# A change to a kernel

A Trainium2 kernel in raw Bass. Each change is traced through the code before it is run; then its result is given, and at the end why.

## The inputs

From the reference program:

~~~python
kernel_name = 'mk_vit_tower_cls_d1_tok_img256_3d28b0'
~~~

The reference program's inputs, by name, type and shape:

~~~text
x: float32 [2, 64, 64, 256]
cls_tok: float32 [1, 1, 256]
L0_tok_qkv_w: float32 [768, 256]
L0_tok_qkv_b: float32 [768]
L0_tok_proj_w: float32 [256, 256]
L0_tok_proj_b: float32 [256]
L0_attn_ke_w1: float32 [256, 256]
L0_attn_ke_b1: float32 [256]
L0_attn_ke_w2: float32 [256, 16]
L0_attn_ke_b2: float32 [16]
L0_attn_qe_w1: float32 [256, 256]
L0_attn_qe_b1: float32 [256]
L0_attn_qe_w2: float32 [256, 16]
L0_attn_qe_b2: float32 [16]
L0_attn_v_w: float32 [256, 256]
L0_attn_v_b: float32 [256]
L0_attn_out_ln_g: float32 [256]
L0_attn_out_ln_b: float32 [256]
L0_attn_out_w: float32 [256, 256]
L0_attn_out_b: float32 [256]
L0_attn_set_weights: float32 [4]
L0_attn_pos_weight: float32 []
L0_attn_gate_w1: float32 [256, 128]
L0_attn_gate_b1: float32 [128]
L0_attn_gate_w2: float32 [128, 1]
L0_attn_gate_b2: float32 [1]
L0_attn_lke_w1: float32 [256, 256]
L0_attn_lke_b1: float32 [256]
L0_attn_lke_w2: float32 [256, 16]
L0_attn_lke_b2: float32 [16]
L0_attn_surprise_scale: float32 []
L0_attn_surprise_bias: float32 []
L0_attn_resonance_scale: float32 []
L0_attn_resonance_threshold: float32 []
L0_attn_ltm_weight: float32 []
L0_attn_pos_freqs: float32 [16]
L0_attn_ltm_binding_mem: complex64 [16, 256]
L0_attn_ltm_count: float32 []
L0_ffn_attention_mask: float32 [8, 1, 1, 4096]
L0_ffn_wr: float32 [256, 1]
L0_ffn_br: float32 [1]
L0_ffn_w1: float32 [256, 1024]
L0_ffn_b1: float32 [1024]
L0_ffn_w2: float32 [1024, 256]
L0_ffn_b2: float32 [256]
~~~

## The kernel

This version passes the check below. Parts that the changes do not touch are left out, as marked.

~~~python
from contextlib import ExitStack
import numpy as np
import concourse.bass as bass
from concourse import mybir
ALU = mybir.AluOpType
ACT = mybir.ActivationFunctionType
AX_X = mybir.AxisListType.X
F32 = mybir.dt.float32
F32R = mybir.dt.float32r
BF16 = mybir.dt.bfloat16
I32 = mybir.dt.int32
P = 128
B, IMG, DIM = 2, 64, 256
KC = DIM // P
# ... lines 15 to 17 left out
NPAIR = B * IMG * IMG // P
UNIT = 4
NUNIT = NPAIR // UNIT
UTOK = UNIT * P
TPB = IMG * IMG // P
CLS = NPAIR
NT = NPAIR + 1
EPS = 1e-5
SCALE = HD ** -0.5
C_ID, C_TRI, C_STRICT, C_ONES = 0, P, 2 * P, 3 * P
C_COS = 4 * P
C_SIN = C_COS + HD
# ... lines 30 to 36 stand in the diff
HI, LO = 0, 1
def high(ap):
    return ap.bitcast(F32)
def parts(f):
    return f(HI), f(LO)
def product(nc, out, lhs, rhs, start, stop):
    nc.tensor.matmul(out, lhs[HI], rhs[HI], start=start, stop=False)
    nc.tensor.matmul(out, lhs[HI], rhs[LO], start=False, stop=False)
    return nc.tensor.matmul(out, lhs[LO], rhs[HI], start=False, stop=stop)
def tokenizer(nc, g, a):
    with ExitStack() as ctx:
        sb = lambda name, shape, dt=F32: ctx.enter_context(nc.sbuf_tensor(name, shape, dt))
        sem = lambda name: ctx.enter_context(nc.semaphore(name))
# ... lines 50 to 82 left out
        const, h, raw = g["const"], g["h"], g["raw"]
        ident = const[:, C_ID:C_ID + P]
# ... lines 85 to 115 left out
        with nc.Block() as block:
            @block.sync
            def _(sp):
# ... lines 119 to 131 left out
            def _(pe):
# ... lines 133 to 197 left out
            def _(dve):
# ... lines 199 to 251 left out
            def _(pool):
# ... lines 253 to 271 left out
            def _(act):
# ... lines 273 to 319 left out
NHID = 7
# ... lines 321 to 324 left out
NCOL = NPH + 1
# ... lines 326 to 330 left out
def normaliser(nc, g, block_name):
    with ExitStack() as ctx:
        sb = lambda name, shape, dt=F32: ctx.enter_context(nc.sbuf_tensor(name + block_name, shape, dt))
        sem = lambda name: ctx.enter_context(nc.semaphore(name + block_name))
        raw, mean, rstd = g["raw"], g["mean"], g["rstd"]
        view = raw[:, :].rearrange("p (t f) -> p t f", f=6)
        dif, var = sb("dif", [P, NT]), sb("var", [P, NT])
        step_done, var_ready, std_ready = sem("ln_step_done"), sem("var_ready"), sem("std_ready")
# ... lines 339 to 354 left out
            def _(act):
                act.wait_ge(var_ready, 1)
                nc.scalar.activation(var[:, :], var[:, :], ACT.Sqrt).then_inc(std_ready, 1)
def encoders(nc, g, a):
    with ExitStack() as ctx:
        sb = lambda name, shape, dt=F32: ctx.enter_context(nc.sbuf_tensor(name, shape, dt))
        sem = lambda name: ctx.enter_context(nc.semaphore(name))
        EU, RING, BUF = 2, 4, 3
        SPLIT = NHID - 1
        UNITS, ETOK = NPAIR // EU, EU * P
        w1, wv, w2 = g["enc_w1"], g["enc_wv"], g["enc_w2"]
        b1 = sb("enc_b1", [P, NHID])
        b2 = sb("enc_b2", [NCOL, 2])
        xn = sb("xn", [P, EU, DIM])
        xn_t = sb("xn_t", [P, 2, KC, ETOK], F32R)
        hid = sb("hid", [P, BUF, ETOK])
        hid_hl = sb("hid_hl", [P, 2, SPLIT, ETOK], F32R)
        ph_t = sb("ph_t", [P, ETOK])
        b_loaded, b2_ready = sem("enc_b_loaded"), sem("b2_ready")
        xn_ready, xt_ready, xt_high, xt_split = sem("xn_ready"), sem("xt_ready"), sem("xt_high"), sem("xt_split")
        hid_ready, gelu_done, hid_high, hid_split = sem("hid_ready"), sem("gelu_done"), sem("hid_high"), sem("hid_split")
# ... lines 376 to 379 left out
        ring = g["bank"][4:8]
        h, V, th, mean, rstd, ident = g["h"], g["V"], g["th"], g["mean"], g["rstd"], g["const"][:, C_ID:C_ID + P]
        ones3, bias3 = g["ones3"], g["bias3"]
        is_cls = lambda u: isinstance(u, int) and u == UNITS
        first = lambda u: isinstance(u, int) and u == 0
        tiles = lambda u: 1 if is_cls(u) else EU
        def tokens(u, ap):
            return ap[:, :].rearrange("p (k n) -> p k n", k=KC)[:, :, 0:tiles(u) * P]
        def order(eng, unit):
            unit(0)
            with eng.Fori(1, UNITS - 1) as u:
                unit(u)
            unit(UNITS - 1)
            unit(UNITS)
        with nc.Block() as block:
            @block.sync
            def _(sp):
                for dst, src in ((b1[:, :], a["enc_b1"]), (b2[:, :], a["enc_b2"])):
                    sp.dma_start(dst, src).then_inc(b_loaded, 16)
# ... lines 399 to 401 left out
                def normalise(u):
                    after(dve, xt_ready, u)
                    for i in range(tiles(u)):
                        t = u * EU + i
                        n = nc.vector.tensor_scalar(xn[:, i, :], h[:, bass.ds(t * DIM, DIM)], mean[:, bass.ds(t, 1)],
                                                    rstd[:, bass.ds(t, 1)], ALU.subtract, ALU.mult)
                    n.then_inc(xn_ready, 1)
                def low_xt(u):
                    dve.wait_ge(xt_high, u + 1)
                    n = tiles(u) * P
                    nc.vector.tensor_tensor(xn_t[:, LO, :, 0:n], tokens(u, ps_t), high(xn_t[:, HI, :, 0:n]), ALU.subtract).then_inc(xt_split, 1)
# ... lines 413 to 444 left out
                def high_xt(u):
                    act.wait_ge(xt_ready, u + 1)
                    after(act, v_ready, u)
                    n = tiles(u) * P
                    nc.scalar.activation(xn_t[:, HI, :, 0:n], tokens(u, ps_t), ACT.Copy).then_inc(xt_high, 1)
# ... lines 450 to 482 left out
            def _(pe):
# ... lines 484 to 496 left out
                def unit(u):
# ... lines 498 to 536 left out
NBIAS = 7 * DIM
def prologue(nc, g, a):
    with ExitStack() as ctx:
        sb = lambda name, shape, dt=F32: ctx.enter_context(nc.sbuf_tensor(name, shape, dt))
        sem = lambda name: ctx.enter_context(nc.semaphore(name))
        row = sb("bias_row", [1, NBIAS])
        parts = sb("bias_parts", [1, 3, NBIAS], BF16)
# ... lines 544 to 550 left out
        shift_ready, wout_loaded, ltm_loaded = sem("shift_ready"), sem("wout_loaded"), sem("ltm_loaded")
        const, scal, sc, wout, st, post, rpos = g["const"], g["scal"], g["sc"], g["wout"], g["st"], g["post"], g["rpos"]
        bias_ready, arguments_ready = sem("bias_ready"), sem("arguments_ready")
        ps = g["bank"][0]
        with nc.Block() as block:
            @block.sync
            def _(sp):
                sp.dma_start(const[:, :], a["const"]).then_inc(loaded, 16)
                sp.dma_start(row[:, :], a["bias"]).then_inc(loaded, 16)
                sp.dma_start(scal[:, :], a["scal"].to_broadcast([P, NSCAL])).then_inc(loaded, 16)
                sp.dma_start(g["h"][:, CLS * DIM:NT * DIM], a["cls"].to_broadcast([P, DIM])).then_inc(loaded, 16)
                sp.dma_start(wout[:, :, :], a["out_w"].rearrange("(k p) n -> p k n", p=P)).then_inc(wout_loaded, 16)
                sp.dma_start(lng[:, :], a["ln_g"]).then_inc(wout_loaded, 16)
                sp.dma_start(lnb[:, :], a["ln_b"]).then_inc(wout_loaded, 16)
                sp.dma_start(ltm[LT:P, :], a["ltm"]).then_inc(ltm_loaded, 16)
                sp.wait_ge(bias_ready, 1)
                sp.dma_start(g["bias3"][:, :], parts[:, :, :]).then_inc(bias_sent, 16)
                sp.wait_ge(bias_sent, 16)
            @block.tensor
            def _(pe):
                pe.wait_ge(wout_loaded, 48)
                pe.wait_ge(loaded, 64)
                for k in range(KC):
                    m = nc.tensor.matmul(ps[0:1, 0:DIM], lnb[:, k:k + 1], wout[:, k, :], start=(k == 0), stop=(k == KC - 1))
                m.then_inc(shift_ready, 1)
            @block.vector
            def _(dve):
                count = [0]
                def done(ins):
                    count[0] += 1
                    ins.then_inc(step_done, 1)
                    dve.wait_ge(step_done, count[0])
# ... lines 583 to 636 left out
            def _(act):
                act.wait_ge(arguments_ready, 1)
                p3 = ph[:, :].rearrange("p (t f) -> p t f", f=PLANES)
                n3 = turns[:, :].rearrange("p (t f) -> p t f", f=PLANES)
                nc.scalar.activation(sc["setw"], sc["setw"], ACT.Exp, accum_out=t[:, 1:2]).then_inc(act_done, 1)
                nc.scalar.activation(sc["posw"], sc["posw"], ACT.Tanh).then_inc(act_done, 1)
                nc.scalar.activation(sc["ltmw"], sc["ltmw"], ACT.Tanh).then_inc(act_done, 1)
                nc.scalar.activation(post[:, 0:TPB, 1, :], p3, ACT.Sin).then_inc(act_done, 1)
                nc.scalar.activation(post[:, 0:TPB, 0, :], n3, ACT.Sin, bias=g["half_pi"][:, :], scale=-1.0).then_inc(act_done, 1)
                nc.scalar.activation(posn[:, :], posn[:, :], ACT.Sqrt).then_inc(act_done, 1)
                nc.scalar.activation(sc["count"], sc["count"], ACT.Sqrt).then_inc(act_done, 1)
def phasors(nc, g):
    with ExitStack() as ctx:
        sb = lambda name, shape, dt=F32: ctx.enter_context(nc.sbuf_tensor(name, shape, dt))
        sem = lambda name: ctx.enter_context(nc.semaphore(name))
        th, trig, wg, gg, sc, const, rpos = g["th"], g["trig"], g["wg"], g["gg"], g["sc"], g["const"], g["rpos"]
# ... lines 653 to 661 left out
        step_done, sums_ready, square_ready, root_ready = sem("ph_step_done"), sem("sums_ready"), sem("square_ready"), sem("root_ready")
        arg_ready, surprise_ready, arg2_ready, gate_ready = sem("arg_ready"), sem("surprise_ready"), sem("arg2_ready"), sem("gate_ready")
        ps_pre, ps_tot = g["bank"][0:2]
        with nc.Block() as block:
            @block.vector
            def _(dve):
                count = [0]
                V = nc.vector
                def done(ins):
                    count[0] += 1
                    ins.then_inc(step_done, 1)
                    dve.wait_ge(step_done, count[0])
# ... lines 674 to 730 left out
            def _(act):
# ... lines 732 to 744 left out
            def _(pe):
                pe.wait_ge(trig_ready, 2)
                for b in range(B):
                    for c in range(2):
                        keys = trig[:, b * TPB:(b + 1) * TPB, c, COL_K:COL_K + JOINT].rearrange("p t f -> p f t")
                        at = (b * 2 + c) * JOINT * TPB
                        for dst, col in ((ps_pre, C_STRICT), (ps_tot, C_ONES)):
                            n = nc.tensor.matmul(dst[:, at:at + JOINT * TPB], const[:, col:col + P], keys, start=True, stop=True)
                n.then_inc(sums_ready, 1)
def retrieval(nc, g):
    with ExitStack() as ctx:
        sb = lambda name, shape, dt=F32: ctx.enter_context(nc.sbuf_tensor(name, shape, dt))
        sem = lambda name: ctx.enter_context(nc.semaphore(name))
        kq, st, post, trig, V, h, raw = g["kq"], g["st"], g["post"], g["trig"], g["V"], g["h"], g["raw"]
        wg, gg, sc, const, wout, ones3, bias3 = g["wg"], g["gg"], g["sc"], g["const"], g["wout"], g["ones3"], g["bias3"]
        ident = const[:, C_ID:C_ID + P]
# ... lines 761 to 763 left out
        ln_raw, ln_agg, ln_std, ln_rstd = sb("ln_raw", [P, 2, 6]), sb("ln_agg", [P, 2, 2]), sb("ln_std", [P, 2]), sb("ln_rstd", [P, 2])
# ... lines 765 to 768 left out
        yt_ready, yt_copied, w_ready, h_done, cls_kept = sem("yt_ready"), sem("yt_copied"), sem("w_ready"), sem("h_done"), sem("cls_kept")
# ... lines 770 to 773 left out
        def order(eng, step):
            for s in range(1 + LAGS):
                step(0, CLS, s, 1, None, s % 4)
            with eng.Fori(0, B) as b:
                for s in range(LAGS):
                    step(1 + b * TPB, b * TPB, s, TPB, b, s % 4)
                with eng.Fori(LAGS // 4, TPB // 4) as r:
                    for i in range(4):
                        step(1 + b * TPB, b * TPB, r * 4 + i, TPB, b, i)
                for s in range(TPB, TPB + LAGS):
                    step(1 + b * TPB, b * TPB, s, TPB, b, s % 4)
        def live(s, lag, n):
            return not isinstance(s, int) or 0 <= s - lag < n
# ... lines 787 to 792 stand in the diff
                    return column.unsqueeze(2).to_broadcast([P, 2, KF // 2])
                def step(n0, t0, s, n, b, q):
                    if live(s, 0, n):
# ... lines 796 to 806 left out
                        nc.gpsimd.tensor_tensor(fq, tile[:, :, COL_Q:COL_Q + KF // 2], wide(gg[:, 0, bass.ds(t, 1)]), ALU.mult).then_inc(query_scaled, 1)
# ... lines 808 to 812 left out
                        nc.gpsimd.tensor_tensor(fq, fq, sc["wtab"].unsqueeze(1).to_broadcast([P, 2, KF // 2]), ALU.mult).then_inc(kq_ready, 1)
                order(pool, step)
            @block.tensor
            def _(pe):
                def step(n0, t0, s, n, b, q):
                    m = q % 2
                    if live(s, 0, n):
# ... lines 820 to 823 left out
                        nc.tensor.transpose(ps_kq[:, P:2 * P], kq[:, q, 1, :], ident).then_inc(kqt_ready, 1)
# ... lines 825 to 863 left out
            def _(act):
                def step(n0, t0, s, n, b, q):
# ... lines 866 to 882 left out
                    if live(s, 3, n):
# ... lines 884 to 886 left out
                        nc.scalar.activation(y_t[:, 1 - m, :, :], ps_yt[:, 0:DIM].rearrange("p (k n) -> p k n", k=KC), ACT.Copy).then_inc(yt_copied, 1)
                order(act, step)
            @block.vector
            def _(dve):
                def step(n0, t0, s, n, b, q):
                    m = q % 2
                    if b is None and s == 0:
                        dve.wait_ge(kq_ready, 1)
                        nc.vector.tensor_copy(kcls[:, :], kq[0:1, 0, 0, :]).then_inc(cls_kept, 1)
                        nc.vector.tensor_copy(vcls[:, :], V[0:1, CLS * DIM:NT * DIM]).then_inc(cls_kept, 1)
                    if live(s, 2, n):
                        no, t = n0 + s - 2, s - 2
                        dve.wait_ge(o_ready, no + 1)
                        nc.vector.bn_stats(ln_raw[:, m, :], ps_o[m][:, 0:DIM]).then_inc(raw_done, 1)
# ... lines 901 to 908 left out
                    if live(s, 3, n):
                        no = n0 + s - 3
                        dve.wait_ge(std_done, no + 1)
                        nc.vector.reciprocal(ln_rstd[:, 1 - m:2 - m], ln_std[:, 1 - m:2 - m]).then_inc(rstd_done, 1)
                        dve.wait_ge(rstd_done, no + 1)
                        after(dve, yt_ready, two_before(no, s - 3))
                        nc.vector.tensor_scalar(y[:, 1 - m, :], ps_o[1 - m][:, 0:DIM], ln_agg[:, 1 - m, 0:1], ln_rstd[:, 1 - m:2 - m],
                                                ALU.subtract, ALU.mult).then_inc(y_ready, 1)
                    if live(s, 2, n):
                        nc.vector.bn_aggr(ln_agg[:, m, :], ln_raw[:, m, :]).then_inc(agg_done, 1)
                    if live(s, 4, n):
                        no, t = n0 + s - 4, t0 + s - 4
                        dve.wait_ge(w_ready, no + 1)
                        tile = h[:, bass.ds(t * DIM, DIM)]
                        nc.vector.tensor_tensor(tile, ps_w[:, 0:DIM], tile, ALU.add).then_inc(h_done, 1)
# ... lines 924 to 942 stand in the diff
        cnt = sb("cnt", [P, B, NCAND])
        key, cand, sign, cut = (sb(n, [P, B, NCAND], I32) for n in ("key", "cand", "sign", "cut"))
        over = sb("over", [P, B, NCAND])
        dig_f, dig_i = sb("dig_f", [P, B]), sb("dig_i", [P, B], I32)
# ... lines 947 to 956 stand in the diff
            def _(sp):
# ... lines 958 to 981 stand in the diff
                    ins.then_inc(step_done, 1)
                    dve.wait_ge(step_done, count[0])
# ... lines 984 to 986 left out
                with dve.Fori(0, NPAIR // SLOTS) as r:
                    for i in range(SLOTS):
                        weigh(r * SLOTS + i, i).then_inc(w_done, 1)
                    dve.wait_ge(w_done, (r + 1) * SLOTS)
# ... lines 991 to 998 left out
                for r in range(ROUNDS):
# ... lines 1000 to 1009 left out
                    V.tensor_reduce(cnt[:, :, :], ge[:, :, :, :], AX_X, ALU.add).then_inc(sums_wanted, 1)
                    dve.wait_ge(sums_ready, r + 1)
# ... lines 1012 to 1020 left out
                thr = prefix[:, :].bitcast(F32).unsqueeze(2).to_broadcast([P, B, COLS])
                V.tensor_tensor(gt[:, :, :], w[:, :, :], thr, ALU.is_gt)
                done(V.tensor_tensor(eq[:, :, :], w[:, :, :], thr, ALU.is_equal))
# ... lines 1024 to 1176 stand in the diff
                            after(act, y_ready, u * HC)
                        if c >= RING:
# ... lines 1179 to 1189 stand in the diff
            def _(pe):
                def turn(u):
# ... lines 1192 to 1202 stand in the diff
                    for c in range(FC):
# ... lines 1204 to 1217 stand in the diff
                            for k in range(FC):
                                if c == 0 and i == 0:
                                    pe.wait_ge(hid_split, u * FC + k + 1)
# ... lines 1221 to 1223 left out
def constants():
# ... lines 1225 to 1238 left out
    c[:, C_HEAD:C_HEAD + 4] = p[:, None] // HD == np.arange(4)
    c[:, C_POS:C_POS + TPB] = 1 + p[:, None] + P * np.arange(TPB)
    seg = np.ones((8, TPB))
# ... lines 1242 to 1247 stand in the diff
        g = {"bank": [ctx.enter_context(nc.psum_tensor(f"bank{i}", [P, 512], F32)) for i in range(8)]}
        g["const"] = sb("const", [P, NCONST])
        g["h"] = sb("h", [P, NT * DIM])
        g["raw"] = sb("raw", [P, NT * 6])
        g["mean"], g["rstd"] = sb("mean", [P, NT]), sb("rstd", [P, NT])
# ... lines 1253 to 1255 left out
        g["sc"] = {}
        for name, n in (("setw", SETS), ("posw", 1), ("rscale", 1), ("rthr", 1), ("count", 1), ("ltmw", 1), ("nthr", 1), ("wtab", KF // 2)):
            g["sc"][name] = scalars[:, at:at + n]
# ... lines 1259 to 1265 stand in the diff
            g["st"] = sm("st", [P, 2, DIM])
            g["post"] = sm("post", [P, TPB + 1, 2, PLANES])
            g["rpos"] = sm("rpos", [P, TPB])
# ... lines 1269 to 1276 left out
                encoders(nc, g, a)
            g["trig"], g["kq"] = sm("trig", [P, NT, 2, NPH]), sm("kq", [P, 4, 2, P])
            phasors(nc, g)
# ... lines 1280 to 1287 stand in the diff
def kernel(**inputs):
    import concourse.bacc as bacc
    from concourse.bass_utils import run_bass_kernel_spmd
# ... lines 1291 to 1293 left out
    w2 = np.zeros((NHID * P, NCOL), np.float32)
# ... lines 1295 to 1300 left out
        w2[at:at + hidden, col:col + n] = i[f"attn_{name}_w2"]
        b2[col:col + n, 0] = i[f"attn_{name}_b2"]
        at += hidden
# ... lines 1304 to 1309 stand in the diff
        "qkv_w": i["tok_qkv_w"].T,
        "proj_w": i["tok_proj_w"].T,
# ... lines 1312 to 1336 left out
~~~

## The check

Each version is built for the chip and then run in the instruction-level simulator with its race detector on. The run must end, and the outputs must be finite and agree with the reference within bounds. A version can fail by a data race, a semaphore race, a deadlock, NaN or inf, wrong values, a read of memory that it has not written, or a refusal by the build. The simulator fills memory that was never written with NaN and refuses most reads of bytes that still belong to an earlier tile.

## Change 1, to the kernel above

~~~diff
--- before.py
+++ after.py
@@ -30,7 +30,16 @@
 C_HEAD = C_SIN + HD
 C_POS = C_HEAD + 4
 C_SEG = C_POS + TPB
+SEQ = IMG * IMG + 1
+ROUTED = SEQ // 2 - 1
+PACK = -(-ROUTED // P)
+COLS = TPB + 1
 NCONST = C_SEG + 8 * TPB
+C_IOTA = 0
+C_HIGH = C_IOTA + P
+C_LOW = C_HIGH + COLS
+C_BASE = C_LOW + COLS
+NPLACE = C_BASE + B * PACK
 def after(eng, sem, value):
     if not isinstance(value, int) or value > 0:
         eng.wait_ge(sem, value)
@@ -787,6 +796,17 @@
         def two_before(no, t):
             return no if isinstance(t, int) and t == 0 else no - 1
         with nc.Block() as block:
+            @block.sync
+            def _(sp):
+                sp.wait_ge(h_done, 1)
+                for b in range(B):
+                    sp.dma_start(g["rows"][b * SEQ:b * SEQ + 1, :], h[0:1, CLS * DIM:NT * DIM]).then_inc(g["rows_stored"], 16)
+                for b in range(B):
+                    with sp.Fori(0, TPB // UNIT) as r:
+                        sp.wait_ge(h_done, 1 + b * TPB + (r + 1) * UNIT)
+                        sp.dma_start(g["rows"][bass.ds(b * SEQ + 1 + r * UTOK, UTOK), :].rearrange("(i p) d -> p i d", p=P),
+                                     h[:, bass.ds((b * TPB + r * UNIT) * DIM, UNIT * DIM)].rearrange("p (i d) -> p i d", d=DIM)
+                                     ).then_inc(g["rows_stored"], 16)
             @block.gpsimd
             def _(pool):
                 def wide(column):
@@ -924,19 +944,18 @@
                         dve.wait_ge(h_done, no + 1)
                         nc.vector.bn_stats(raw[:, bass.ds(t * 6, 6)], tile)
                 order(dve, step)
-ROUTED = (IMG * IMG + 1) // 2 - 1
 FH = 4 * DIM
 FC = FH // P
 DIGIT, ROUNDS = 4, 8
 NCAND = 2 ** DIGIT - 1
-COLS = TPB + 1
-def router(nc, g, a):
+ROW_STORES = B * (TPB // UNIT + 1)
+def router(nc, g, a, out):
     with ExitStack() as ctx:
         sb = lambda name, shape, dt=F32: ctx.enter_context(nc.sbuf_tensor(name, shape, dt))
         sem = lambda name: ctx.enter_context(nc.semaphore(name))
-        h, mean, rstd, sw, const = g["h"], g["mean"], g["rstd"], g["sw"], g["const"]
+        h, mean, rstd, wr, const = g["h"], g["mean"], g["rstd"], g["wr"], g["const"]
         SLOTS = 8
-        wr, prod = sb("wr", [P, DIM + 1]), sb("w_prod", [P, SLOTS, DIM])
+        prod = sb("w_prod", [P, SLOTS, DIM])
         tok_w = sb("tok_w", [P, NT])
         w = sb("w_cols", [P, B, COLS])
         ge = sb("ge", [P, B, NCAND, COLS])
@@ -947,10 +966,22 @@
         prefix = sb("prefix", [P, B], I32)
         gt, eq, rank = sb("gt", [P, B, COLS]), sb("eq", [P, B, COLS]), sb("rank", [P, B, COLS])
         ngt = sb("ngt", [P, B])
+        shift_n = sb("shift_n", [P, NT])
+        base = sb("base", [P, 2, UNIT, DIM])
+        place, digit = sb("place", [P, B, COLS], I32), sb("place_digit", [P, 2, B, COLS], I32)
+        row_of, tile_of = sb("row_of", [P, B, COLS]), sb("tile_of", [P, B, COLS])
+        in_tile = sb("in_tile", [P, B, COLS, PACK])
+        at_row = sb("at_row", [P, B, COLS, P], BF16)
+        found = sb("found", [P, B, COLS, 2, PACK], BF16)
+        place_c = sb("place_c", [P, NPLACE])
+        spot = sb("spot", [P, B, PACK])
+        shift_ready, base_scaled, base_ready, found_ready, idx_ready = sem("r_shift_ready"), sem("base_scaled"), sem("base_ready"), sem("found_ready"), sem("idx_ready")
         step_done, sums_wanted, sums_ready = sem("r_step_done"), sem("sums_wanted"), sem("r_sums_ready")
         w_done, wr_loaded, w_high = sem("w_done"), sem("wr_loaded"), sem("ffn_w_high")
         digits = sb("digits", [P, ROUNDS, NCAND], I32)
-        ps, ps_rank, ps_cols = g["bank"][0:3]
+        ps, ps_rank, ps_cols, ps_idx = g["bank"][0:4]
+        rows = out.rearrange("b t d -> (b t) d")
+        base_stored = g["base_stored"]
         ones, tri = const[:, C_ONES:C_ONES + P], const[:, C_TRI:C_TRI + P]
         with nc.Block() as block:
             @block.sync
@@ -958,24 +989,59 @@
                 sp.dma_start(wr[:, :], a["ffn_wr"].to_broadcast([P, DIM + 1])).then_inc(wr_loaded, 16)
                 sp.dma_start(digits[:, :, :], a["digits"].to_broadcast([P, ROUNDS * NCAND])
                              .rearrange("p (r n) -> p r n", r=ROUNDS)).then_inc(wr_loaded, 16)
+                sp.dma_start(place_c[:, :], a["places"]).then_inc(wr_loaded, 16)
                 sp.dma_start(g["ffn_w1"][:, :, :], a["ffn_w1"].rearrange("(k p) n -> p k n", p=P)).then_inc(wr_loaded, 16)
                 sp.dma_start(g["ffn_w2"][:, :, :], a["ffn_w2"].rearrange("(k p) n -> p k n", p=P)).then_inc(wr_loaded, 16)
                 sp.dma_start(g["ffn_b1"][:, :], a["ffn_b1"]).then_inc(wr_loaded, 16)
-                sp.wait_ge(wr_loaded, 80)
+                for b in range(B):
+                    with sp.Fori(0, TPB // UNIT // 2) as r:
+                        for i in range(2):
+                            sp.wait_ge(base_ready, b * (TPB // UNIT) + r * 2 + i + 1)
+                            sp.dma_start(rows[bass.ds(b * SEQ + 1 + (r * 2 + i) * UTOK, UTOK), :].rearrange("(i p) d -> p i d", p=P),
+                                         base[:, i, :, :]).then_inc(base_stored[i], 16)
+                sp.wait_ge(base_ready, NUNIT + 1)
+                for b in range(B):
+                    sp.dma_start(rows[b * SEQ:b * SEQ + 1, :], base[0:1, 0, 0, :]).then_inc(base_stored[0], 16)
+            def two_at_a_time(eng, unit):
+                unit(0, 0)
+                unit(1, 1)
+                with eng.Fori(1, NUNIT // 2) as r:
+                    unit(r * 2, 0)
+                    unit(r * 2 + 1, 1)
+                unit(NUNIT, 0)
             @block.scalar
             def _(act):
-                act.wait_ge(wr_loaded, 80)
+                act.wait_ge(wr_loaded, 6 * 16)
                 for name in ("ffn_w1", "ffn_w2"):
                     nc.scalar.activation(g[name + "_hl"][:, HI], g[name][:, :, :], ACT.Copy).then_inc(w_high, 1)
+                def normalise(u, m):
+                    if not (isinstance(u, int) and u < 2):
+                        act.wait_ge(base_stored[m], 16 * ((u - m) // 2) if isinstance(u, int) else (u - m) * 8)
+                    for i in range(1 if isinstance(u, int) and u == NUNIT else UNIT):
+                        t = u * UNIT + i
+                        n = nc.scalar.activation(base[:, m, i, :], h[:, bass.ds(t * DIM, DIM)], ACT.Identity,
+                                                 bias=shift_n[:, bass.ds(t, 1)], scale=rstd[:, bass.ds(t, 1)])
+                    n.then_inc(base_scaled, 1)
+                act.wait_ge(shift_ready, 2)
+                two_at_a_time(act, normalise)
             @block.gpsimd
             def _(pool):
+                def add(u, m):
+                    n = 1 if isinstance(u, int) and u == NUNIT else UNIT
+                    pool.wait_ge(base_scaled, u + 1)
+                    x = base[:, m, 0:n, :].rearrange("p i d -> p (i d)")
+                    nc.gpsimd.tensor_tensor(x, x, h[:, bass.ds(u * UNIT * DIM, n * DIM)], ALU.add).then_inc(base_ready, 1)
+                two_at_a_time(pool, add)
                 for i, name in enumerate(("ffn_w1", "ffn_w2")):
                     pool.wait_ge(w_high, i + 1)
                     nc.gpsimd.tensor_tensor(g[name + "_hl"][:, LO], g[name][:, :, :], high(g[name + "_hl"][:, HI]), ALU.subtract)
             @block.vector
             def _(dve):
-                dve.wait_ge(wr_loaded, 80)
                 V = nc.vector
+                V.tensor_tensor(shift_n[:, :], mean[:, :], rstd[:, :], ALU.mult).then_inc(shift_ready, 1)
+                dve.wait_ge(shift_ready, 1)
+                V.tensor_scalar(shift_n[:, :], shift_n[:, :], -1.0, None, ALU.mult).then_inc(shift_ready, 1)
+                dve.wait_ge(wr_loaded, 6 * 16)
                 count = [0]
                 def done(ins):
                     count[0] += 1
@@ -1024,153 +1090,236 @@
                 V.tensor_reduce(ngt[:, :], gt[:, :, :], AX_X, ALU.add).then_inc(sums_wanted, 1)
                 dve.wait_ge(sums_ready, ROUNDS + 1)
                 done(V.tensor_scalar(ngt[:, :], ps[:, 0:B], -1.0, float(ROUTED), ALU.mult, ALU.add))
-                for b in range(B):
-                    n = V.tensor_tensor_scan(rank[:, b, :], ones[:, 0:COLS], ps_cols[:, b * COLS:(b + 1) * COLS], 0.0, ALU.mult, ALU.add)
-                done(n)
-                flat = rank[:, :, :].rearrange("p b t -> p (b t)")
-                done(V.tensor_tensor(flat, flat, ps_cols[:, 0:B * COLS], ALU.subtract))
-                done(V.tensor_tensor(flat, flat, ps_rank[:, 0:B * COLS], ALU.add))
+                def ranks():
+                    for b in range(B):
+                        n = V.tensor_tensor_scan(rank[:, b, :], ones[:, 0:COLS], ps_cols[:, b * COLS:(b + 1) * COLS], 0.0, ALU.mult, ALU.add)
+                    done(n)
+                    flat = rank[:, :, :].rearrange("p b t -> p (b t)")
+                    done(V.tensor_tensor(flat, flat, ps_cols[:, 0:B * COLS], ALU.subtract))
+                    done(V.tensor_tensor(flat, flat, ps_rank[:, 0:B * COLS], ALU.add))
+                ranks()
                 for b in range(B):
                     n = V.tensor_scalar(rank[:, b, :], rank[:, b, :], ngt[:, b:b + 1], None, ALU.is_le)
                 done(n)
                 done(V.tensor_tensor(eq[:, :, :], eq[:, :, :], rank[:, :, :], ALU.mult))
-                done(V.tensor_tensor(gt[:, :, :], gt[:, :, :], eq[:, :, :], ALU.add))
-                V.tensor_tensor(sw[:, 0:NPAIR].rearrange("p (b t) -> p b t", b=B), gt[:, :, 1:COLS], w[:, :, 1:COLS], ALU.mult)
-                V.tensor_tensor(sw[:, NPAIR:NPAIR + B], gt[:, :, 0], w[:, :, 0], ALU.mult)
+                V.tensor_tensor(gt[:, :, :], gt[:, :, :], eq[:, :, :], ALU.add).then_inc(sums_wanted, 1)
+                dve.wait_ge(sums_ready, ROUNDS + 2)
+                ranks()
+                done(V.tensor_tensor(rank[:, :, :], rank[:, :, :], gt[:, :, :], ALU.mult))
+                done(V.tensor_scalar(rank[:, :, :], rank[:, :, :], -1.0, None, ALU.add))
+                done(V.tensor_copy(place[:, :, :], rank[:, :, :]))
+                V.tensor_scalar(digit[:, 0], place[:, :, :], P - 1, None, ALU.bitwise_and)
+                done(V.tensor_scalar(digit[:, 1], place[:, :, :], P.bit_length() - 1, None, ALU.arith_shift_right))
+                V.tensor_copy(row_of[:, :, :], digit[:, 0])
+                done(V.tensor_copy(tile_of[:, :, :], digit[:, 1]))
+                for b in range(B):
+                    n = V.tensor_tensor(in_tile[:, b], tile_of[:, b, :].unsqueeze(2).to_broadcast([P, COLS, PACK]),
+                                        place_c[:, C_IOTA:C_IOTA + PACK].unsqueeze(1).to_broadcast([P, COLS, PACK]), ALU.is_equal)
+                done(n)
+                for b in range(B):
+                    for e, c in enumerate((C_HIGH, C_LOW)):
+                        V.tensor_tensor(found[:, b, :, e, :], in_tile[:, b], place_c[:, c:c + COLS].unsqueeze(2).to_broadcast([P, COLS, PACK]), ALU.mult)
+                    V.tensor_tensor(at_row[:, b], row_of[:, b, :].unsqueeze(2).to_broadcast([P, COLS, P]),
+                                    place_c[:, C_IOTA:C_IOTA + P].unsqueeze(1).to_broadcast([P, COLS, P]), ALU.is_equal).then_inc(found_ready, 1)
+                dve.wait_ge(idx_ready, B)
+                sums = ps_idx[:, 0:B * 2 * PACK].rearrange("p (b e n) -> p b e n", b=B, e=2)
+                done(V.tensor_scalar(spot[:, :, :], sums[:, :, 0, :], float(P), None, ALU.mult))
+                done(V.tensor_tensor(spot[:, :, :], spot[:, :, :], sums[:, :, 1, :], ALU.add))
+                flat = spot[:, :, :].rearrange("p b n -> p (b n)")
+                done(V.tensor_tensor(flat, flat, place_c[:, C_BASE:C_BASE + B * PACK], ALU.add))
+                V.tensor_copy(g["idx"][:, :], flat)
             @block.tensor
             def _(pe):
                 for r in range(ROUNDS):
                     pe.wait_ge(sums_wanted, r + 1)
                     nc.tensor.matmul(ps[:, 0:B * NCAND], ones, cnt[:, :, :].rearrange("p b n -> p (b n)"), start=True, stop=True).then_inc(sums_ready, 1)
                 pe.wait_ge(sums_wanted, ROUNDS + 1)
-                eqs = eq[:, :, :].rearrange("p b t -> p (b t)")
-                nc.tensor.matmul(ps_rank[:, 0:B * COLS], tri, eqs, start=True, stop=True)
-                nc.tensor.matmul(ps_cols[:, 0:B * COLS], ones, eqs, start=True, stop=True)
+                def prefix_sums(marks):
+                    marks = marks[:, :, :].rearrange("p b t -> p (b t)")
+                    nc.tensor.matmul(ps_rank[:, 0:B * COLS], tri, marks, start=True, stop=True)
+                    return nc.tensor.matmul(ps_cols[:, 0:B * COLS], ones, marks, start=True, stop=True)
+                prefix_sums(eq)
                 nc.tensor.matmul(ps[:, 0:B], ones, ngt[:, :], start=True, stop=True).then_inc(sums_ready, 1)
+                pe.wait_ge(sums_wanted, ROUNDS + 2)
+                prefix_sums(gt).then_inc(sums_ready, 1)
+                for b in range(B):
+                    pe.wait_ge(found_ready, b + 1)
+                    for c in range(COLS):
+                        n = nc.tensor.matmul(ps_idx[:, b * 2 * PACK:(b + 1) * 2 * PACK], at_row[:, b, c, :], found[:, b, c, :, :],
+                                             start=(c == 0), stop=(c == COLS - 1))
+                    n.then_inc(idx_ready, 1)
 def feed_forward(nc, g, a, out):
     with ExitStack() as ctx:
         sb = lambda name, shape, dt=F32: ctx.enter_context(nc.sbuf_tensor(name, shape, dt))
         sem = lambda name: ctx.enter_context(nc.semaphore(name))
         RING = 4
-        w1, w2, b1 = g["ffn_w1_hl"], g["ffn_w2_hl"], g["ffn_b1"]
+        UNITS = B * PACK // UNIT
+        w1, w2, b1, wr = g["ffn_w1_hl"], g["ffn_w2_hl"], g["ffn_b1"], g["wr"]
+        hc = sb("f_h", [P, 2, UNIT, DIM])
         xn = sb("f_xn", [P, UNIT, DIM])
         xn_t = sb("f_xn_t", [P, 2, KC, UTOK], F32R)
         hid = sb("f_hid", [P, RING, UTOK])
         hid_hl = sb("f_hid_hl", [P, 2, FC, UTOK], F32R)
         res = sb("f_res", [P, 2, UNIT, DIM])
+        take, put = sb("take", [P, 2, UNIT], I32), sb("put", [P, 2, UNIT], I32)
+        ln_raw, ln_agg, ln_std, ln_rstd = sb("f_raw", [P, UNIT, 6]), sb("f_agg", [P, UNIT, 2]), sb("f_std", [P, UNIT]), sb("f_rstd", [P, UNIT])
+        prod, sw = sb("f_prod", [P, UNIT, DIM]), sb("f_sw", [P, 2, UNIT])
+        take_ready, put_ready, h_cleared = sem("take_ready"), sem("put_ready"), sem("h_cleared")
+        gathered, scattered = [sem("gathered0"), sem("gathered1")], [sem("scattered0"), sem("scattered1")]
+        raw_ready, agg_ready, std_ready, rstd_ready, sums_done, sw_ready = sem("f_raw_ready"), sem("f_agg_ready"), sem("f_std_ready"), sem("f_rstd_ready"), sem("f_sums_done"), sem("f_sw_ready")
         xn_ready, base_done, xt_ready, xt_high, xt_split = sem("f_xn_ready"), sem("f_base_done"), sem("f_xt_ready"), sem("f_xt_high"), sem("f_xt_split")
         hid_ready, gelu_done, hid_high, hid_split = sem("f_hid_ready"), sem("f_gelu_done"), sem("f_hid_high"), sem("f_hid_split")
         y_ready, res_ready = sem("f_y_ready"), sem("f_res_ready")
-        stored = [sem("stored0"), sem("stored1")]
         ps_t0, ps_t1 = g["bank"][0:2]
         ring, ps_y = g["bank"][2:2 + RING], g["bank"][2 + RING:8]
-        h, mean, rstd, sw, ident = g["h"], g["mean"], g["rstd"], g["sw"], g["const"][:, C_ID:C_ID + P]
+        idx, ident = g["idx"], g["const"][:, C_ID:C_ID + P]
         ones3, bias3 = g["ones3"], g["bias3"]
         HC = UNIT // 2
-        is_cls = lambda u: isinstance(u, int) and u == NUNIT
-        tiles = lambda u: 1 if is_cls(u) else UNIT
+        rows = out.rearrange("b t d -> (b t) d")
         first = lambda u: isinstance(u, int) and u == 0
+        exists = lambda u: not isinstance(u, int) or u < UNITS
         def order(eng, unit):
             unit(0, 0)
             unit(1, 1)
-            with eng.Fori(1, NUNIT // 2 - 1) as r:
+            with eng.Fori(1, UNITS // 2 - 1) as r:
                 unit(r * 2, 0)
                 unit(r * 2 + 1, 1)
-            unit(NUNIT - 2, 0)
-            unit(NUNIT - 1, 1)
-            unit(NUNIT, 0)
+            unit(UNITS - 2, 0)
+            unit(UNITS - 1, 1)
+        def dmas(u, m):
+            return 16 * UNIT * ((u - m) // 2) if isinstance(u, int) else (u - m) * (16 * UNIT // 2)
         with nc.Block() as block:
-            @block.sync
-            def _(sp):
-                rows = out.rearrange("b t d -> (b t) d")
-                seq = IMG * IMG + 1
-                for b in range(B):
-                    with sp.Fori(0, NUNIT // B // 2) as r:
-                        for i in range(2):
-                            sp.wait_ge(res_ready, (b * (NUNIT // B) + r * 2 + i + 1) * HC)
-                            sp.dma_start(rows[bass.ds(b * seq + 1 + (r * 2 + i) * UTOK, UTOK), :].rearrange("(i p) d -> p i d", p=P),
-                                         res[:, i, :, :]).then_inc(stored[i], 16)
-                for b in range(B):
-                    sp.wait_ge(res_ready, NUNIT * HC + b + 1)
-                    sp.dma_start(rows[b * seq:b * seq + 1, :], res[0:1, 0, b, :]).then_inc(stored[0], 16)
-                sp.wait_ge(stored[0], 16 * (NUNIT // 2 + B))
-                sp.wait_ge(stored[1], 16 * (NUNIT // 2))
+            @block.gpsimd
+            def _(pool):
+                def gather(u, m):
+                    pool.wait_ge(take_ready, u + 1)
+                    if not (isinstance(u, int) and u < 2):
+                        pool.wait_ge(xn_ready, u - 1)
+                        pool.wait_ge(base_done, u - 1)
+                    for i in range(UNIT):
+                        nc.gpsimd.indirect_dma_start(hc[:, m, i, :], None, g["rows"], bass.IndirectOffsetOnAxis(ap=take[:, m, i:i + 1], axis=0),
+                                                     bounds_check=B * SEQ - 1, oob_is_err=False).then_inc(gathered[m], 16)
+                def add(u, m):
+                    pool.wait_ge(xn_ready, u + 1)
+                    if not (isinstance(u, int) and u < 2):
+                        pool.wait_ge(scattered[m], dmas(u, m))
+                    nc.gpsimd.tensor_tensor(res[:, m, :, :], hc[:, m, :, :], xn[:, :, :], ALU.add).then_inc(base_done, 1)
+                def scatter(u, m):
+                    pool.wait_ge(put_ready, u + 1)
+                    for i in range(UNIT):
+                        if i % 2 == 0:
+                            pool.wait_ge(res_ready, u * HC + i // 2 + 1)
+                        nc.gpsimd.indirect_dma_start(rows, bass.IndirectOffsetOnAxis(ap=put[:, m, i:i + 1], axis=0), res[:, m, i, :], None,
+                                                     bounds_check=B * SEQ - 1, oob_is_err=False).then_inc(scattered[m], 16)
+                def unit(u, m):
+                    if first(u):
+                        pool.wait_ge(g["rows_stored"], 16 * ROW_STORES)
+                        pool.wait_ge(h_cleared, 1)
+                        gather(0, 0)
+                        gather(1, 1)
+                        add(0, 0)
+                    if exists(u + 2):
+                        gather(u + 2, m)
+                    if exists(u + 1):
+                        add(u + 1, 1 - m)
+                    if first(u):
+                        pool.wait_ge(g["base_stored"][0], 16 * (NUNIT // 2 + B))
+                        pool.wait_ge(g["base_stored"][1], 16 * (NUNIT // 2))
+                    scatter(u, m)
+                order(pool, unit)
+                for m in range(2):
+                    pool.wait_ge(scattered[m], 16 * UNIT * (UNITS // 2))
             @block.vector
             def _(dve):
-                def normalise(u):
+                nc.vector.memset(hc[:, :, :, :], 0.0).then_inc(h_cleared, 1)
+                def taken(u, m):
+                    if not (isinstance(u, int) and u < 2):
+                        dve.wait_ge(gathered[m], dmas(u, m))
+                    nc.vector.tensor_copy(take[:, m, :], idx[:, bass.ds(u * UNIT, UNIT)]).then_inc(take_ready, 1)
+                def statistics(u, m):
+                    dve.wait_ge(gathered[m], dmas(u + 2, m))
+                    for i in range(UNIT):
+                        n = nc.vector.bn_stats(ln_raw[:, i, :], hc[:, m, i, :])
+                    n.then_inc(raw_ready, 1)
+                    dve.wait_ge(raw_ready, u + 1)
+                    for i in range(UNIT):
+                        n = nc.vector.bn_aggr(ln_agg[:, i, :], ln_raw[:, i, :])
+                    n.then_inc(agg_ready, 1)
+                def normalise(u, m):
+                    dve.wait_ge(std_ready, u + 1)
+                    nc.vector.reciprocal(ln_rstd[:, :], ln_std[:, :]).then_inc(rstd_ready, 1)
+                    dve.wait_ge(rstd_ready, u + 1)
                     after(dve, xt_ready, u)
                     after(dve, base_done, u)
-                    for i in range(tiles(u)):
-                        t = u * UNIT + i
-                        n = nc.vector.tensor_scalar(xn[:, i, :], h[:, bass.ds(t * DIM, DIM)], mean[:, bass.ds(t, 1)],
-                                                    rstd[:, bass.ds(t, 1)], ALU.subtract, ALU.mult)
+                    for i in range(UNIT):
+                        n = nc.vector.tensor_scalar(xn[:, i, :], hc[:, m, i, :], ln_agg[:, i, 0:1], ln_rstd[:, i:i + 1], ALU.subtract, ALU.mult)
                     n.then_inc(xn_ready, 1)
+                    dve.wait_ge(xn_ready, u + 1)
+                    for i in range(UNIT):
+                        nc.vector.scalar_tensor_tensor(out=prod[:, i, :], in0=xn[:, i, :], scalar=1.0, in1=wr[:, 0:DIM],
+                                                       op0=ALU.mult, op1=ALU.mult, accum_out=sw[:, m, i:i + 1]).then_inc(sums_done, 1)
+                    dve.wait_ge(sums_done, (u + 1) * UNIT)
+                    nc.vector.tensor_scalar(sw[:, m, :], sw[:, m, :], wr[:, DIM:DIM + 1], None, ALU.add).then_inc(sw_ready, 1)
                 def low_xt(u):
                     dve.wait_ge(xt_high, u + 1)
-                    n = tiles(u) * P
                     for k, src in enumerate((ps_t0, ps_t1)):
-                        t = nc.vector.tensor_tensor(xn_t[:, LO, k, 0:n], src[:, 0:n], high(xn_t[:, HI, k, 0:n]), ALU.subtract)
+                        t = nc.vector.tensor_tensor(xn_t[:, LO, k, :], src[:, :], high(xn_t[:, HI, k, :]), ALU.subtract)
                     t.then_inc(xt_split, 1)
                 def low_hid(u, chunks):
-                    n = tiles(u) * P
                     for c in chunks:
                         dve.wait_ge(hid_high, u * FC + c + 1)
-                        nc.vector.tensor_tensor(hid_hl[:, LO, c, 0:n], hid[:, c % RING, 0:n], high(hid_hl[:, HI, c, 0:n]),
+                        nc.vector.tensor_tensor(hid_hl[:, LO, c, :], hid[:, c % RING, :], high(hid_hl[:, HI, c, :]),
                                                 ALU.subtract).then_inc(hid_split, 1)
                 def combine(u, m):
-                    for c in range(1 if is_cls(u) else HC):
+                    if not (isinstance(u, int) and u < 2):
+                        dve.wait_ge(scattered[m], dmas(u, m))
+                    nc.vector.tensor_copy(put[:, m, :], idx[:, bass.ds(u * UNIT, UNIT)]).then_inc(put_ready, 1)
+                    dve.wait_ge(sw_ready, u + 1)
+                    dve.wait_ge(base_done, u + 1)
+                    for c in range(HC):
                         dve.wait_ge(y_ready, u * HC + c + 1)
-                        dve.wait_ge(base_done, u + 1)
-                        if not (isinstance(u, int) and u < 2):
-                            dve.wait_ge(stored[m], 16 * ((u - m) // 2) if isinstance(u, int) else (u - m) * 8)
                         for i in range(2):
-                            t = NPAIR + i if is_cls(u) else u * UNIT + 2 * c + i
-                            src = 0 if is_cls(u) else i
-                            base = h[:, CLS * DIM:NT * DIM] if is_cls(u) else h[:, bass.ds(t * DIM, DIM)]
-                            k = nc.vector.scalar_tensor_tensor(out=res[:, m, 2 * c + i, :], in0=ps_y[c][:, src * DIM:(src + 1) * DIM],
-                                                               scalar=sw[:, bass.ds(t, 1)], in1=base, op0=ALU.mult, op1=ALU.add)
-                            if is_cls(u):
-                                k.then_inc(res_ready, 1)
-                        if not is_cls(u):
-                            k.then_inc(res_ready, 1)
+                            y = res[:, m, 2 * c + i, :]
+                            k = nc.vector.scalar_tensor_tensor(out=y, in0=ps_y[c][:, i * DIM:(i + 1) * DIM],
+                                                               scalar=sw[:, m, 2 * c + i:2 * c + i + 1], in1=y, op0=ALU.mult, op1=ALU.add)
+                        k.then_inc(res_ready, 1)
                 def unit(u, m):
                     if first(u):
-                        normalise(u)
-                        low_xt(u)
+                        taken(0, 0)
+                        taken(1, 1)
+                        statistics(0, 0)
+                        normalise(0, 0)
+                        low_xt(0)
+                    if exists(u + 2):
+                        taken(u + 2, m)
+                    if exists(u + 1):
+                        statistics(u + 1, 1 - m)
                     low_hid(u, range(FC // 2))
-                    if not is_cls(u):
-                        normalise(u + 1)
+                    if exists(u + 1):
+                        normalise(u + 1, 1 - m)
                     low_hid(u, range(FC // 2, FC))
-                    if not is_cls(u):
+                    if exists(u + 1):
                         low_xt(u + 1)
                     combine(u, m)
                 order(dve, unit)
-            @block.gpsimd
-            def _(pool):
-                def unit(u, m):
-                    pool.wait_ge(xn_ready, u + 1)
-                    for i in range(tiles(u)):
-                        tile = h[:, bass.ds((u * UNIT + i) * DIM, DIM)]
-                        n = nc.gpsimd.tensor_tensor(tile, tile, xn[:, i, :], ALU.add)
-                    n.then_inc(base_done, 1)
-                order(pool, unit)
             @block.scalar
             def _(act):
+                def deviation(u):
+                    act.wait_ge(agg_ready, u + 1)
+                    nc.scalar.activation(ln_std[:, :], ln_agg[:, :, 1], ACT.Sqrt, bias=g["eps"][:, :]).then_inc(std_ready, 1)
                 def high_xt(u):
                     act.wait_ge(xt_ready, u + 1)
                     after(act, hid_ready, u * FC)
-                    n = tiles(u) * P
                     for k, src in enumerate((ps_t0, ps_t1)):
-                        t = nc.scalar.activation(xn_t[:, HI, k, 0:n], src[:, 0:n], ACT.Copy)
+                        t = nc.scalar.activation(xn_t[:, HI, k, :], src[:, :], ACT.Copy)
                     t.then_inc(xt_high, 1)
                 def high_hid(u, c):
-                    n = tiles(u) * P
                     act.wait_ge(gelu_done, u * FC + c + 1)
-                    nc.scalar.activation(hid_hl[:, HI, c, 0:n], hid[:, c % RING, 0:n], ACT.Copy).then_inc(hid_high, 1)
+                    nc.scalar.activation(hid_hl[:, HI, c, :], hid[:, c % RING, :], ACT.Copy).then_inc(hid_high, 1)
                 def unit(u, m):
-                    n = tiles(u) * P
                     if first(u):
-                        high_xt(u)
+                        deviation(0)
+                        high_xt(0)
                     for c in range(FC):
                         act.wait_ge(hid_ready, u * FC + c + 1)
                         if c == 1:
@@ -1179,11 +1328,13 @@
                             act.wait_ge(hid_split, u * FC + c + 1 - RING)
                         elif c == 0:
                             after(act, hid_split, u * FC)
-                        nc.scalar.activation(hid[:, c % RING, 0:n], ring[c % RING][:, 0:n], ACT.Gelu_apprx_tanh, bias=b1[:, c:c + 1]).then_inc(gelu_done, 1)
+                        nc.scalar.activation(hid[:, c % RING, :], ring[c % RING][:, :], ACT.Gelu_apprx_tanh, bias=b1[:, c:c + 1]).then_inc(gelu_done, 1)
                         if c:
                             high_hid(u, c - 1)
+                        if c == 1 and exists(u + 1):
+                            deviation(u + 1)
                     high_hid(u, FC - 1)
-                    if not is_cls(u):
+                    if exists(u + 1):
                         high_xt(u + 1)
                 order(act, unit)
             @block.tensor
@@ -1192,11 +1343,10 @@
                     pe.wait_ge(xn_ready, u + 1)
                     after(pe, xt_split, u)
                     for k, dst in enumerate((ps_t0, ps_t1)):
-                        for i in range(tiles(u)):
+                        for i in range(UNIT):
                             t = nc.tensor.transpose(dst[:, i * P:(i + 1) * P], xn[:, i, k * P:(k + 1) * P], ident)
                     t.then_inc(xt_ready, 1)
                 def unit(u, m):
-                    n = tiles(u) * P
                     if first(u):
                         turn(u)
                     pe.wait_ge(xt_split, u + 1)
@@ -1204,14 +1354,14 @@
                         if c >= RING:
                             pe.wait_ge(gelu_done, u * FC + c + 1 - RING)
                         for k in range(KC):
-                            t = product(nc, ring[c % RING][:, 0:n], parts(lambda e: w1[:, e, k, c * P:(c + 1) * P]),
-                                        parts(lambda e: xn_t[:, e, k, 0:n]), k == 0, k == KC - 1)
+                            t = product(nc, ring[c % RING][:, :], parts(lambda e: w1[:, e, k, c * P:(c + 1) * P]),
+                                        parts(lambda e: xn_t[:, e, k, :]), k == 0, k == KC - 1)
                         t.then_inc(hid_ready, 1)
-                    if not is_cls(u):
+                    if exists(u + 1):
                         turn(u + 1)
-                    for c in range(1 if is_cls(u) else HC):
+                    for c in range(HC):
                         after(pe, res_ready, (u - 1) * HC + c + 1)
-                        for i in range(1 if is_cls(u) else 2):
+                        for i in range(2):
                             i0 = (2 * c + i) * P
                             y = ps_y[c][:, i * DIM:(i + 1) * DIM]
                             nc.tensor.matmul(y, ones3[:, :], bias3[:, 6 * DIM:7 * DIM], start=True, stop=False)
@@ -1242,6 +1392,16 @@
     seg[:, 0] = 0
     c[:, C_SEG:] = seg.reshape(1, -1)
     return c
+def places():
+    c = np.zeros((P, NPLACE), np.float32)
+    p = np.arange(P)
+    c[:, C_IOTA:C_HIGH] = p
+    c[:, C_HIGH + 1:C_LOW] = np.arange(TPB)
+    c[:, C_LOW + 1:C_BASE] = 1 + p[:, None]
+    slot = p[:, None] + P * np.arange(PACK)
+    for b in range(B):
+        c[:, C_BASE + b * PACK:C_BASE + (b + 1) * PACK] = b * SEQ + (slot >= ROUTED) * B * SEQ
+    return c
 def program(nc, a, out):
     with ExitStack() as ctx:
         sb = lambda name, shape, dt=F32: ctx.enter_context(nc.sbuf_tensor(name, shape, dt))
@@ -1259,7 +1419,10 @@
             at += n
         g["ones3"], g["bias3"] = sb("ones3", [3, P], BF16), sb("bias3", [3, NBIAS], BF16)
         g["half_pi"], g["eps"] = sb("half_pi", [P, 1]), sb("eps", [P, 1])
-        g["sw"] = sb("sw", [P, NPAIR + B])
+        g["rows"] = nc.dram_tensor("rows", [B * SEQ, DIM], F32, kind="Internal").ap()
+        g["idx"] = sb("idx", [P, B * PACK], I32)
+        g["rows_stored"] = ctx.enter_context(nc.semaphore("rows_stored"))
+        g["base_stored"] = [ctx.enter_context(nc.semaphore(f"base_stored{i}")) for i in range(2)]
         with ExitStack() as mid:
             sm = lambda name, shape, dt=F32: mid.enter_context(nc.sbuf_tensor(name, shape, dt))
             g["wout"] = sm("wout", [P, KC, DIM])
@@ -1280,8 +1443,9 @@
             retrieval(nc, g)
         normaliser(nc, g, "_2")
         g["ffn_w1"], g["ffn_w2"], g["ffn_b1"] = sb("ffn_w1", [P, KC, FH]), sb("ffn_w2", [P, FC, DIM]), sb("ffn_b1", [P, FC])
+        g["wr"] = sb("wr", [P, DIM + 1])
         g["ffn_w1_hl"], g["ffn_w2_hl"] = sb("ffn_w1_hl", [P, 2, KC, FH], F32R), sb("ffn_w2_hl", [P, 2, FC, DIM], F32R)
-        router(nc, g, a)
+        router(nc, g, a, out)
         feed_forward(nc, g, a, out)
 def columns(v):
     return v.reshape(-1, P).T
@@ -1304,6 +1468,7 @@
     digits = (np.arange(1, NCAND + 1, dtype=np.int64)[None, :] << (DIGIT * (ROUNDS - 1 - np.arange(ROUNDS)))[:, None])
     arrays = {
         "const": constants(),
+        "places": places(),
         "digits": digits.astype(np.uint32).view(np.int32).reshape(1, -1),
         "x_t": i["x"].reshape(B, IMG // w, w, IMG // w, w, DIM).transpose(5, 0, 1, 3, 2, 4).reshape(DIM, NUNIT, UTOK),
         "cls": i["cls_tok"].reshape(1, DIM),
~~~

### Trace

**Step 1. Hunks in order.**
- Constants: SEQ=4097, ROUTED=2047, PACK=16, COLS=33, NPLACE=226.
- `retrieval`: a new SP stream stores `h` to DRAM `rows`, incrementing `rows_stored`.
- `router`: `wr` becomes `g["wr"]`. New buffers include `shift_n`, `base`, `place`, `at_row`, `found`, `place_c` and `spot`. Bank 3 becomes `ps_idx`. SP, ACT and Pool write h + norm(h) to `out` through `base`; DVE and PE compute `g["idx"]`.
- `feed_forward`: indirect gather into `hc`, LayerNorm, FFN, scatter from `res`; 8 units in 2 slots.
- `places()`, `program`, `arrays`: the table, `rows`, `idx` and the shared semaphores.

**Step 2. Row stores.** Is the total right? Two CLS stores plus 2×8 units give 18; `ROW_STORES = B * (TPB // UNIT + 1)` = 18. The wait for b=1, r=7 is 1+32+32 = 65, the last `h_done`. The tile is final at `h_done`: `bn_stats` only reads it afterwards, and the printed router and feed_forward no longer write `h`. The only printed wait is for the full total, so mixed DMA completions cannot satisfy it early.

**Step 3. Router loads and shift.** `wr_loaded` receives six DMAs (wr, digits, places, w1, w2, b1) = 96 = `6 * 16`. `shift_n` is written, waited at 1, negated, then ACT waits at 2. Identity gives rstd·h − mean·rstd. Each buffer has its writer before its reader.

**Step 4. The `base` ring.** Pool raises `base_ready` to u+1; SP waits b·8+2r+i+1, which matches. ACT re-enters slot m at u=2 on 16·1, at u=8 on 64, at u=16 (slot 0) on 128. For u=15 in slot 1 the wait is 16·7 = 112. Reuse inside the router is therefore ordered. The last stores, u=15 from slot 1 and the two CLS rows from `base[0:1, 0, 0, :]`, have no wait in the router. Question left open for Step 8: who observes them before `base` is released?

**Step 5. Index arithmetic.** Inclusive rank times `gt`, minus 1, gives 0..2046 or −1. The −1 has tile digit −1, matching none of 0..15. `found` carries high ≤31 and low ≤128, exact in BF16. The matmul sums to 128·t+1+p, CLS to 0, plus b·4097. Slot 2047 gets at least 8194, above the bound 8193, and is skipped; the memset of `hc` covers its first read. Groups b=0 and b=1 share bank 3 but run one after the other; the Trainium skill's PSUM page says the second `first_mm` clears bits, not data. DVE reads after `idx_ready` reaches 2. `ps_rank` and `ps_cols` are rewritten only after `sums_wanted` 10, behind the `done` of the first `ranks()`.

**Step 6. feed_forward counts.** `dmas(2,0)` = 64 is the four gathers of unit 0. In the loop, `statistics(u+1, 1-m)` at u=2 waits (3+2−1)·32 = 128, the second use of slot 1: correct. Last: unit 7 waits dmas(9,1) = 256. `gather(u)` waits for normalisation and add of u−2. `add(u)` and `combine(u)` wait for the scatter of u−2. `put` and `take` are guarded by the same totals. Final scattered totals are 16·4·4 = 256.

**Step 7. Deadlock.** Unit 0: Pool gathers 0 and 1, then add(0) needs `xn_ready` 1, which needs ACT `deviation(0)`, which needs `agg_ready` 1; DVE supplies that from gather 0. ACT `deviation(1)` at c=1 needs gather 1, already issued. A middle unit u: `statistics(u+1)` needs `gather(u+1)`, issued in Pool unit u−1 before its scatter. PE `turn(u+1)` needs `normalise(u+1)`, which needs `add(u)`, also in Pool unit u−1. Unit 7 takes none of the `exists` branches. No cycle. `sw`, `ln_std` and `ln_agg` reuse is ordered by `std_ready`, `agg_ready` and DVE's own waits on `raw_ready` and `xn_ready`.

**Step 8. The open question: lifetime of `base`.** `base` belongs to the router's own `ExitStack`, so its bytes are free when `router` returns. `feed_forward` allocates from the same point. Offsets per partition in the router: prod 8192, tok_w 260, w 264, ge 3960, cnt/key/cand/sign/cut/over 720, dig 16, prefix 8, gt/eq/rank 792, ngt 8, shift_n 260: `base` starts near 14480 and ends near 22672; slot 1 starts near 18576. In feed_forward: hc 0–8192, xn to 12288, xn_t to 20480, hid to 28672. With such stacking, the CLS row (about 14480–15504) lies in the HI part of `xn_t`, and slot 1 lies across the LO part and `hid`.

Which wait orders the new writes after the old DMA reads? The only waits for the full totals are Pool's `pool.wait_ge(g["base_stored"][0], 16 * (NUNIT // 2 + B))` and its partner, placed after gather(0), gather(1), add(0), gather(2) and add(1), directly before `scatter(0)`. ACT's `high_xt(0)` writes `xn_t` HI after `xt_ready` 1, which rests on `xn_ready`, `gathered[0]`, `rows_stored` and `h_cleared`. None of these follows `base_stored`. DVE's `low_xt(0)` and ACT's first gelu into `hid` likewise.

Does the end of the router's block order them? SP finishes once it has issued the stores; the Trainium skill's DMA page states that data has landed only when the full completion semaphore has arrived, and that engine order is no substitute. Nothing after the issue observes those three completions. In time the stores probably finish during the router's long DVE work, but no semaphore says so. This is a read by DMA against a later write by ACT and DVE, unordered.

**Step 9. Remaining places.** DRAM `out`: scatter(0) follows both `base_stored` waits, so base rows and scattered rows are ordered. Space: the printed persistent tensors near 127 KB plus feed_forward near 74 KB stay under 208 KiB; other outer tensors are in left-out lines. Pool operands are all SBUF; each DVE instruction with a PSUM input has only one.

**Step 10. Weighing.** Counts, values and progress hold. The one fault found is the release of `base` while the store of unit 15 and the CLS stores are unobserved, with `xn_t` and `hid` written over those bytes before Pool's wait. The forecast is a data race in SBUF, with some doubt because the overlap rests on the allocator's reuse of addresses and on a block's end not waiting for DMAs.

Verdict before the run: it fails with a data race (chance of passing: 40 in 100).

### Result

The version failed with a data race.

~~~text
RaceCondition: Single-core race (core 0)
WRITE(f_xn_t) without proper synchronization with prior op READ(base) that updates base_stored0 to 160, but this WRITE only waited on base_stored0 >= 128. The prior op is SDMA packets on HWDGE queue of SP (qSPDynamicHW) engines 0 (#121 on engine 0).
Prior Instruction I-3850 :  SP DMACopy out=[dt.float32@out_set+1048832:[[256, 1], [1, 256]]] in=[dt.float32@base_set:[[2048, 1], [1, 256]]] queue=qSPDynamicHW mode=Copy oob_is_err=True cce_op=AluOpType.bypass single_packet=False ant_dge_precooked=True  update:S[base_stored0]+=16
Current Instruction I-5226 : ACT Activation out=[dt.float32r@f_xn_t_set+512:[[2048, 128], [1, 512]]] in=[dt.float32@bank1_set:[[512, 128], [1, 512]], 0, 1, 0] func=ActivationFunctionType.Copy  update:S[f_xt_high]++1
~~~

## Trying a fix

Step 8 found it: I-3850 is SP's second CLS store from `base`, raising `base_stored0` to 160. I-5226 is `high_xt(0)` writing `f_xn_t`, and ACT's last wait was 128, for unit 16. SP must see both totals, slot 1's 128 included, before the router releases `base`.

~~~diff
--- before.py
+++ after.py
@@ -1003,4 +1003,6 @@
                 for b in range(B):
                     sp.dma_start(rows[b * SEQ:b * SEQ + 1, :], base[0:1, 0, 0, :]).then_inc(base_stored[0], 16)
+                sp.wait_ge(base_stored[0], 16 * (NUNIT // 2 + B))
+                sp.wait_ge(base_stored[1], 16 * (NUNIT // 2))
             def two_at_a_time(eng, unit):
                 unit(0, 0)
~~~

SP waits for 16·(8+2) = 160 and 16·8 = 128, the exact totals, before its stream ends, as `prologue` does with `bias_sent`. The block's end then orders every later write after the reads of `base`. All these stores precede the waits, so no deadlock arises. Pool's later waits stay valid. The indirect gathers and scatters in `feed_forward` may still hide a second fault, since the first run stopped early in that block. Chance of passing: 77 in 100.

The patched version passed the check.

The run confirms that a wait in SP's own stream, before the block ends, orders the later writes after the reads of `base`; the patched version was not run on a chip. It cures the fault. It gives up the overlap of the last base stores with the start of `feed_forward`, on all engines, and makes Pool's two `base_stored` waits there redundant. No run tested the slot 1 wait alone.

## Why change 1 failed

The deciding rule comes from the Trainium skill's DMA page: only the full completion count shows that a DMA has finished, and issue order does not. Before the change, the router stored nothing from its own buffers, and the stores from `res` were covered by `sp.wait_ge(stored[0], 16 * (NUNIT // 2 + B))` and its partner at the end of SP's stream.

The hazard is real on a chip: a late CLS store could send transposed, normalised activations to a CLS row of `out`, and the row would stay wrong if the router had not picked it. No version was run on a chip.

The trace in hindsight. Step 8 decided it: the assumed stacking put the CLS row inside `f_xn_t`, whose HI k=1 part recounts to 14336–16384, the write in the message. Step 4 had raised the question with the right counts, 128 and 112. One sentence of Step 8 goes too far: Pool's two waits do observe the three completions, but `high_xt(0)`, `low_xt(0)` and the first gelu are not ordered after them. Step 5 is wrong about the memset of `hc`: the slots numbered 2047 fall in units 3 and 7, where `hc` already holds a row gathered for an earlier unit. The first run settles both stated doubts: addresses are reused across the two functions, and the end of a block alone does not cover SP's outstanding DMA. The patched version shows that it suffices once SP has waited for both totals. The unit 15 store from slot 1, also named in Step 8, was likely racing too; the first run stopped before showing it. Step 9's space sum rested partly on left-out lines.

To carry over. When a function can end with an SP or ACT DMA outstanding on its scoped SBUF buffer, check that a wait for the full semaphore total precedes the first compute write to the reused bytes on every writing engine, and the first read too where the DMA writes the buffer. A wait by another engine counts only if the accessing engine's own chain passes through it.
